# A change to a kernel

A Trainium2 kernel in raw Bass. Each change is traced through the code before it is run; then its result is given, and at the end why.

## The inputs

From the reference program:

~~~python
kernel_name = 'mk_gnn_preln_d1_gnn_r8_954763'
_drawn_inputs = setup_inputs
def setup_inputs(seed: int=0):
    np.random.seed(seed)
    _w = jnp.asarray
    def _rec_inputs():
        import jax
        import jax.numpy as jnp
        _gk = jax.random.key(seed)
        x = -0.000202 + 1 * jax.random.normal(jax.random.fold_in(_gk, 1), (12500, 128), jnp.float32)
        src = jax.random.randint(jax.random.fold_in(_gk, 2), (400000,), 0, 12500, jnp.int32)
        dst = jax.random.randint(jax.random.fold_in(_gk, 3), (400000,), 0, 12500, jnp.int32)
        _o = jnp.argsort(dst, stable=True)
        src = src[_o]
        dst = dst[_o]
        return (x, src, dst)
    x, src, dst = _rec_inputs()
    def _L0_gnn_setup():
        import jax, jax.numpy as jnp
        import numpy as np
        N_NODES = 6250
        N_EDGES = 100000
        DIM = 128
        BN_EPS = 1e-05
        key = jax.random.key(seed)
        ks = jax.random.split(key, 12)
        d = DIM
        s = 1.0 / np.sqrt(d)
        x = jax.random.normal(ks[0], (N_NODES, d), dtype=jnp.float32)
        edge_index = jax.random.randint(ks[1], (2, N_EDGES), 0, N_NODES, dtype=jnp.int64)
        W_msg = jax.random.uniform(ks[2], (d, d), jnp.float32, -s, s)
        b_msg = jax.random.uniform(ks[3], (d,), jnp.float32, -s, s)
        sa = 1.0 / np.sqrt(2 * d)
        W_att = jax.random.uniform(ks[4], (2 * d, 1), jnp.float32, -sa, sa)
        b_att = jax.random.uniform(ks[5], (1,), jnp.float32, -sa, sa)
        W_ih = jax.random.uniform(ks[6], (3 * d, d), jnp.float32, -s, s)
        b_ih = jax.random.uniform(ks[7], (3 * d,), jnp.float32, -s, s)
        W_hh = jax.random.uniform(ks[8], (3 * d, d), jnp.float32, -s, s)
        b_hh = jax.random.uniform(ks[9], (3 * d,), jnp.float32, -s, s)
        gamma = jnp.ones((d,), jnp.float32)
        beta = jnp.zeros((d,), jnp.float32)
        return {'x': x, 'edge_index': edge_index, 'W_msg': W_msg, 'b_msg': b_msg, 'W_att': W_att, 'b_att': b_att, 'W_ih': W_ih, 'b_ih': b_ih, 'W_hh': W_hh, 'b_hh': b_hh, 'gamma': gamma, 'beta': beta}
    _L0_gnn_all = _L0_gnn_setup()
    _L0_gnn_in = {k: v for k, v in _L0_gnn_all.items() if k in ('W_msg', 'b_msg', 'W_att', 'b_att', 'W_ih', 'b_ih', 'W_hh', 'b_hh', 'gamma', 'beta')}
    del _L0_gnn_all
    return {'x': x, 'src': src, 'dst': dst, 'L0_gnn_W_msg': _L0_gnn_in['W_msg'], 'L0_gnn_b_msg': _L0_gnn_in['b_msg'], 'L0_gnn_W_att': _L0_gnn_in['W_att'], 'L0_gnn_b_att': _L0_gnn_in['b_att'], 'L0_gnn_W_ih': _L0_gnn_in['W_ih'], 'L0_gnn_b_ih': _L0_gnn_in['b_ih'], 'L0_gnn_W_hh': _L0_gnn_in['W_hh'], 'L0_gnn_b_hh': _L0_gnn_in['b_hh'], 'L0_gnn_gamma': _L0_gnn_in['gamma'], 'L0_gnn_beta': _L0_gnn_in['beta']}
def setup_inputs(seed=0):
    import zlib
    import numpy as np
    out = dict(_drawn_inputs(seed))
    spreads = {'L0_gnn_gamma': (1.0, 0.2), 'L0_gnn_beta': (0.0, 0.1)}
    factors = {'L0_gnn_b_ih': 4.688, 'L0_gnn_b_hh': 4.889}
    for name, (base, spread) in spreads.items():
        noise = np.random.default_rng([zlib.crc32(name.encode()), seed]).standard_normal(out[name].shape)
        drawn = base * np.exp(spread * noise) if base else spread * noise
        out[name] = jnp.asarray(drawn.astype(out[name].dtype))
    for name, factor in factors.items():
        out[name] = (out[name] * factor).astype(out[name].dtype)
    return out
~~~

## The kernel

This version passes the check below. Parts that the changes do not touch are left out, as marked.

~~~python
from contextlib import ExitStack
import concourse.bass as bass
from concourse import mybir
F32 = mybir.dt.float32
I32 = mybir.dt.int32
U32 = mybir.dt.uint32
ALU = mybir.AluOpType
ACT = mybir.ActivationFunctionType
# ... lines 9 to 15 stand in the diff
EPS = 1e-5
BOUNDED = "node ids and counts of blocks: 0 to the number of nodes by their definition"
def up(n, m):
# ... lines 19 to 24 stand in the diff
    return (turn, b - k) if b >= k else (turn - 1, b - k + PER_TURN)
def wait_reuse(engine, semaphore, times):
    if not (isinstance(times, int) and times == 0):
        engine.wait_ge(semaphore, times)
def gnn_program(nc, x, src, dst, W_msg, b_msg, W_att, b_att, W_ih, b_ih, W_hh, b_hh, gamma, beta, out):
    NODES, D = x.shape
    EDGES = src.shape[0]
    assert D == P and EDGES % P == 0
    TILES = EDGES // P
    ROWS = next(r for r in range(P, 0, -1) if TILES % r == 0)
    COLS = TILES // ROWS
    STEPS = up(TILES, SLOTS)
    TURNS = STEPS // SLOTS
    EXTRA = up((NODES - 1) // P, SLOTS)
# ... lines 39 to 45 stand in the diff
    LAST = NODES - (CHUNKS - 1) * CHUNK
    FULL_TURNS = (CHUNKS - 1) // PER_TURN
# ... lines 48 to 53 stand in the diff
    ex_starts_dram = nc.dram_tensor("extra_starts", (EXTRA, 1), I32, kind="Internal").ap()
    def width_of(c):
        return LAST if isinstance(c, int) and c == CHUNKS - 1 else CHUNK
    with ExitStack() as ctx:
        def sb(name, shape, dt=F32):
            return ctx.enter_context(nc.sbuf_tensor(name, shape, dt))
        def sem(name):
            return ctx.enter_context(nc.semaphore(name))
        def sems(name, n):
            return [sem(f"{name}{i}") for i in range(n)]
        ident = sb("ident", [P, P])
        ones = sb("ones", [P, P])
        before = sb("before", [P, P])
        lane = sb("lane", [P, P])
        lane_p = sb("lane_p", [P, 1])
        eps = sb("eps", [P, 1])
        w_table = sb("w_table", [P, ROW])
        w_att_dst = sb("w_att_dst", [P, 1])
        w_att_dst_wide = sb("w_att_dst_wide", [P, P])
# ... lines 73 to 80 left out
        src_cols = sb("src_cols", [P, STEPS + EXTRA + SLOTS])
        dst_cols = sb("dst_cols", [P, STEPS + EXTRA])
        records = sb("records", [1, TURNS + EXTRA_TURNS, REC], I32)
        agg = sb("agg", [P, PAD])
        region = sb("region", [P, max(PAD, CHUNKS * CHUNK)])
        dst_score = region[:, 0:PAD]
# ... lines 87 to 103 left out
        xbuf = sb("xbuf", [P, 4, TPC, P])
        zbuf = sb("zbuf", [P, 2, TPC, P])
        hbuf = sb("hbuf", [P, 2, CHUNK])
        rows_out = sb("rows_out", [P, 2, TPC, ROW])
        stats = sb("stats", [P, 2, TPC, 6])
        mv = sb("mv", [P, 2, TPC, 2])
        std = sb("std", [P, 2, TPC])
        rstd = sb("rstd", [P, 2, TPC])
        edge_int = sb("edge_int", [ROWS, 4, 2, P], I32)
# ... lines 113 to 120 stand in the diff
        t_blk = sb("t_blk", [P, P])
        n_blk = sb("n_blk", [P, P])
        bn_all = sb("bn_all", [P, BLOCKS, 6])
        bn_mv = sb("bn_mv", [P, 2])
        bn = sb("bn", [P, 4])
# ... lines 126 to 134 stand in the diff
        firsts_loaded = sem("firsts_loaded")
        records_loaded = sem("records_loaded")
        consts_made = sem("consts_made")
        waits_passed = sem("waits_passed")
        wide_made = sem("wide_made")
# ... lines 140 to 145 left out
        agg_zeroed = sem("agg_zeroed")
        x_loaded = sems("x_loaded", 4)
        edges_loaded = sems("edges_loaded", 4)
        stats_done = sems("stats_done", 2)
# ... lines 150 to 156 stand in the diff
        score_summed = sem("score_summed")
        rows_done = sems("rows_done", 2)
        score_done = sem("score_done")
        table_stored = sems("table_stored", 2)
        h_stored = sems("h_stored", 2)
# ... lines 162 to 174 stand in the diff
        ex_counts_summed = sem("ex_counts_summed")
# ... lines 176 to 182 left out
        ex_idx_first = sem("ex_idx_first")
# ... lines 184 to 191 left out
        d_done = sem("d_done")
# ... lines 193 to 199 stand in the diff
        y_turned = sems("y_turned", 2)
        o_done = sems("o_done", 4)
        o_stored = sems("o_stored", 4)
        def record(turn, engine):
            _, values = nc.values_load_multi_w_load_instructions(
                records[0:1, bass.ds(turn, 1), 0:SLOTS + 1].rearrange("o t r -> o (t r)"), engines=[engine],
                min_val=0, max_val=NODES, skip_runtime_bounds_check_because=BOUNDED)
            return values
# ... lines 208 to 215 left out
        @block.sync
# ... lines 217 to 223 stand in the diff
                else:
                    for j, n in tiles_of(LAST):
                        sp.dma_start(xbuf[0:n, b, j, :], x[c * CHUNK + j * P:c * CHUNK + j * P + n, :]
                                     ).then_inc(x_loaded[b], 16)
# ... lines 228 to 234 left out
            def store_h(turn, b):
                c = PER_TURN * turn + b
                sp.wait_ge(h_done[b % 2], uses(turn, b, 2) + 1)
                sp.dma_start(hT_dram[:, bass.ds(c * CHUNK, width_of(c))], hbuf[:, b % 2, 0:width_of(c)]
                             ).then_inc(h_stored[b % 2], 16)
            def store_rows(turn, b):
                c = PER_TURN * turn + b
                sp.wait_ge(rows_done[b % 2], uses(turn, b, 2) + 1)
                if width_of(c) == CHUNK:
                    sp.dma_start(table[bass.ds(c * CHUNK, CHUNK), :].rearrange("(t p) d -> p t d", p=P),
                                 rows_out[:, b % 2, :, :]).then_inc(table_stored[b % 2], 16)
                else:
                    for j, n in tiles_of(LAST):
                        sp.dma_start(table[c * CHUNK + j * P:c * CHUNK + j * P + n, :],
                                     rows_out[0:n, b % 2, j, :]).then_inc(table_stored[b % 2], 16)
# ... lines 250 to 264 stand in the diff
                    load_edges(0, b)
            sp.dma_start(w_table[:, 0:D], W_msg).then_inc(table_consts, 16)
            sp.dma_start(w_table[:, D:ROW], W_att[0:D, :]).then_inc(table_consts, 16)
            sp.dma_start(w_att_dst[:, :], W_att[D:2 * D, :]).then_inc(table_consts, 16)
# ... lines 269 to 275 left out
            whole = TILES // SLOTS
# ... lines 277 to 290 left out
            for g in range(3):
                sp.dma_start(b_gates[:, g:g + 1], b_ih[g * P:(g + 1) * P].rearrange("(d o) -> d o", o=1)
                             ).then_inc(gru_consts, 16)
                sp.dma_start(b_gates[:, 3 + g:4 + g], b_hh[g * P:(g + 1) * P].rearrange("(d o) -> d o", o=1)
# ... lines 295 to 301 stand in the diff
                sp.wait_ge(ex_made, 1)
# ... lines 303 to 306 left out
            sp.wait_ge(h_stored[0], 16 * (CHUNKS // 2 + 1))
            sp.wait_ge(h_stored[1], 16 * (CHUNKS // 2))
# ... lines 309 to 331 left out
        def _(pool):
# ... lines 333 to 337 left out
            nc.gpsimd.iota(lane_p[:, :], [[0, 1]], base=0, channel_multiplier=1,
                           allow_small_or_imprecise_dtypes=True).then_inc(consts_made, 1)
            pool.wait_ge(consts_made, 5)
            nc.gpsimd.affine_select(out=ident[:, :], in_=ones[:, :], compare_op=ALU.is_equal, fill=0.0, base=0,
                                    pattern=[[1, P]], channel_multiplier=-1).then_inc(consts_made, 1)
            nc.gpsimd.affine_select(out=before[:, :], in_=ones[:, :], compare_op=ALU.is_gt, fill=0.0, base=0,
                                    pattern=[[1, P]], channel_multiplier=-1).then_inc(consts_made, 1)
# ... lines 345 to 365 stand in the diff
                    row_ring[:, j, :], None, table,
                    bass.IndirectOffsetOnAxis(ap=idx_ring[:, j:j + 1], axis=0)).then_inc(gathered[j], 16)
# ... lines 368 to 380 stand in the diff
            pool.wait_ge(more_totalled, 2)
            with any_extra(pool, ENGINE.Pool):
                pool.wait_ge(ex_idx_made, 1)
                for i, edges in enumerate((src, dst)):
                    nc.gpsimd.indirect_dma_start(
                        ex_int[0:EXTRA, i, :], None, edges.rearrange("(t e) -> t e", e=P),
                        bass.IndirectOffsetOnAxis(ap=ex_idx[0:EXTRA, :], axis=0)).then_inc(ex_gathered, 16)
                pool.wait_ge(ex_idx_first, SLOTS)
                with pool.Fori(TURNS, TURNS + EXTRA_TURNS) as turn:
                    steps(turn)
        @block.scalar
        def _(act):
            def iteration(turn, b):
# ... lines 394 to 429 stand in the diff
                iteration(0, b)
# ... lines 431 to 451 stand in the diff
                                     ).then_inc(r_done, 1)
                nc.scalar.activation(z_blk[:, 0:w], ps[:, 7, Z_SUM][:, 0:w], ACT.Sigmoid, bias=b_rz[:, 1:2]
                                     ).then_inc(z_gate_done, 1)
            def gru_n(c, w):
                act.wait_ge(u_done, c + 1)
                nc.scalar.activation(n_blk[:, 0:w], t_blk[:, 0:w], ACT.Tanh, bias=b_gates[:, 2:3]).then_inc(n_done, 1)
# ... lines 458 to 474 stand in the diff
            with any_extra(act, ENGINE.Activation):
                act.wait_ge(ex_kept, 1)
                for j in range(SLOTS):
                    nc.scalar.copy(idx_ring[:, j:j + 1], src_cols[:, STEPS + j:STEPS + j + 1]).then_inc(ex_idx_first, 1)
                act.wait_ge(ex_records, 16)
                with act.Fori(TURNS, TURNS + EXTRA_TURNS) as turn:
                    starts = record(turn, ENGINE.Activation)
# ... lines 482 to 498 stand in the diff
            gru_rz(BLOCKS - 1, LAST_BLOCK)
            gru_n(BLOCKS - 1, LAST_BLOCK)
            act.wait_ge(bn_line, 1)
            nc.scalar.activation(bn[:, 0:1], bn_mv[:, 1:2], ACT.Sqrt, bias=eps[:, 0:1]).then_inc(bn_std, 1)
            act.wait_ge(bn_line, 5)
            def scale_step(turn, b):
# ... lines 505 to 507 left out
                nc.scalar.activation(hbuf[:, r, 0:w], agg[:, bass.ds(c * CHUNK, w)], ACT.Identity,
                                     bias=bn[:, 3:4], scale=bn[:, 2:3]).then_inc(y_done[r], 1)
# ... lines 510 to 516 left out
        def _(dve):
# ... lines 518 to 521 left out
                dve.wait_ge(dve_line, line[0])
# ... lines 523 to 538 stand in the diff
                        last = nc.vector.bn_aggr(mv[0:n, r, j, :], stats[0:n, r, j, :])
# ... lines 540 to 556 stand in the diff
                                rows_out[:, r, 2 * half:2 * half + 2, :],
                                ps[:, 2 + 2 * r + half, :].rearrange("p (t d) -> p t d", t=2)[:, :, 0:ROW],
                                b_table[:, :].unsqueeze(1).broadcast_to((P, 2, ROW)), ALU.add)
                    else:
                        for j, n in tiles_of(LAST):
# ... lines 562 to 571 stand in the diff
                                    ).then_inc(wide_made, 1)
            for b in range(1, PER_TURN):
                iteration(0, b)
# ... lines 575 to 581 stand in the diff
            link(nc.vector.tensor_scalar(more_i[:, :], more_i[:, :], P.bit_length() - 1, None, ALU.arith_shift_right))
            link(nc.vector.tensor_copy(more_f[:, :], more_i[:, :]))
            nc.vector.tensor_reduce(more_row[:, :], more_f[:, :], AX_X, ALU.add).then_inc(more_counted, 1)
# ... lines 585 to 595 left out
            nc.vector.tensor_tensor(b_rz[:, :], b_gates[:, 0:2], b_gates[:, 3:5], ALU.add).then_inc(gates_kept, 1)
            for g in range(2):
                dve.wait_ge(gates_turned, g + 1)
                nc.vector.tensor_copy(gates[:, 3 * g:3 * g + 3, :],
# ... lines 600 to 618 stand in the diff
                nc.vector.scalar_tensor_tensor(out=t_blk[:, 0:w], in0=ps[:, 7, H_N][:, 0:w], scalar=b_gates[:, 5:6],
                                               in1=r_blk[:, 0:w], op0=ALU.add, op1=ALU.mult).then_inc(t_done, 1)
# ... lines 621 to 623 left out
            def gru_new(c, w):
                dve.wait_ge(n_done, c + 1)
                dve.wait_ge(h_loaded, 16 * (c + 1))
                new = agg[:, bass.ds(c * P, w)]
                nc.vector.tensor_tensor(t_blk[:, 0:w], h_blk[:, 0:w], n_blk[:, 0:w], ALU.subtract).then_inc(d_done, 1)
                dve.wait_ge(d_done, c + 1)
                nc.vector.tensor_tensor(t_blk[:, 0:w], z_blk[:, 0:w], t_blk[:, 0:w], ALU.mult).then_inc(e_done, 1)
                dve.wait_ge(e_done, c + 1)
                nc.vector.tensor_tensor(new, n_blk[:, 0:w], t_blk[:, 0:w], ALU.add).then_inc(new_done, 1)
                dve.wait_ge(new_done, c + 1)
                nc.vector.bn_stats(bn_all[:, bass.ds(c, 1), :].rearrange("p o s -> p (o s)"), new
                                   ).then_inc(block_free, 1)
            blocks_through = dve.alloc_register("dve_blocks_through")
            dve.reg_mov(blocks_through, 0)
# ... lines 638 to 662 stand in the diff
                dve.wait_ge(prefix_summed, 1)
                link(nc.vector.tensor_copy(row_before[:, :], ps[0:ROWS, 7, 0:1]))
                link(nc.vector.tensor_scalar(more_sum[:, :], more_sum[:, :], row_before[:, 0:1], None, ALU.add))
# ... lines 666 to 717 left out
            def out_step(turn, b):
                c, r = PER_TURN * turn + b, b % 2
                dve.wait_ge(y_turned[r], uses(turn, b, 2) + 1)
                wait_reuse(dve, o_stored[b], 16 * turn)
                if width_of(c) == CHUNK:
                    last = nc.vector.tensor_tensor(xbuf[:, b, :, :], ps[:, r, :].rearrange("p (t d) -> p t d", d=D),
                                                   x_again[:, bass.ds(c * TPC, TPC), :], ALU.add)
                else:
                    for j, n in tiles_of(LAST):
# ... lines 727 to 734 stand in the diff
                for b in range(PER_TURN):
# ... lines 736 to 738 left out
        def _(pe):
# ... lines 740 to 770 stand in the diff
            for b in range(1, PER_TURN):
                iteration(0, b)
# ... lines 773 to 779 stand in the diff
            pe.wait_ge(rows_done[0], CHUNKS // 2 + 1)
            pe.wait_ge(rows_done[1], CHUNKS // 2)
# ... lines 782 to 785 left out
            for g in range(2):
                for i in range(3):
                    last = nc.tensor.transpose(ps[:, 5 + g, i * P:(i + 1) * P], gates_nat[:, 3 * g + i, :], ident[:, :])
                last.then_inc(gates_turned, 1)
            pe.wait_ge(gates_kept, 3)
            pe.wait_ge(more_totalled, 2)
# ... lines 792 to 802 stand in the diff
                pe.wait_ge(block_free, c + 1)
                a, h = agg[:, bass.ds(c * P, w)], h_blk[:, 0:w]
# ... lines 805 to 810 left out
            blocks_through = pe.alloc_register("pe_blocks_through")
# ... lines 812 to 814 left out
            with pe.Fori(1, TURNS) as turn:
                _, (complete,) = nc.values_load_multi_w_load_instructions(
                    records[0:1, bass.ds(turn, 1), READY:READY + 1].rearrange("o t r -> o (t r)"),
                    engines=[ENGINE.PE], min_val=0, max_val=NODES, skip_runtime_bounds_check_because=BOUNDED)
                for j in range(SLOTS):
# ... lines 820 to 826 stand in the diff
                pe.wait_ge(prefix_made, 1)
                nc.tensor.matmul(ps[0:ROWS, 7, 0:1], before[0:ROWS, 0:ROWS], more_sum[:, COLS - 1:COLS],
# ... lines 829 to 834 left out
                for i in range(2):
                    last = nc.tensor.transpose(ps[:, 6, i * P:i * P + EXTRA], ex_f[0:EXTRA, i, :],
# ... lines 837 to 845 left out
            def back_step(turn, b):
                c, r = PER_TURN * turn + b, b % 2
                pe.wait_ge(y_done[r], uses(turn, b, 2) + 1)
                if not isinstance(turn, int) or c >= 2:
                    t2, b2 = back(turn, b, 2)
# ... lines 851 to 878 left out
~~~

## The check

Each version is built for the chip and then run in the instruction-level simulator with its race detector on. The run must end, and the outputs must be finite and agree with the reference within bounds. A version can fail by a data race, a semaphore race, a deadlock, NaN or inf, wrong values, a read of memory that it has not written, or a refusal by the build. The simulator fills memory that was never written with NaN and refuses most reads of bytes that still belong to an earlier tile. The race detector takes semaphore waits and drains, with what follows from them, as order. Queue order serves between TensorE's matmuls and transposes, except in the row-tile case below; on another engine it does not order a compute instruction's write after an earlier compute instruction's read, whatever the distance. It also counts as data races, when nothing orders them, two engines on one PSUM bank and 32-partition quadrant, reads included; two matmuls from different row tiles of one tiling mode into one bank and quadrant; and two Pool instructions in which different Q7 cores both read or both write the same 16 partitions, the cores being counted from each operand's start partition. A wait on an engine's compute instruction covers its earlier compute instructions. Most reads of SBUF or PSUM bytes last written under another tensor's name are refused, padding included.

## Change 1, to the kernel above

~~~diff
--- before.py
+++ after.py
@@ -9,7 +9,9 @@
 AX_X = mybir.AxisListType.X
 ENGINE = mybir.EngineType
 P = 128
-SLOTS = 8
+SLOTS = 16
+RING = 4
+LAG = 2
 CHUNK = 512
 TPC = CHUNK // P
 PER_TURN = 4
@@ -19,6 +21,8 @@
     return -(-n // m) * m
 def tiles_of(width):
     return [(j, min(P, width - j * P)) for j in range(-(-width // P))]
+def earlier(turn, j, k):
+    return (j - k, turn + 1) if j >= k else (j - k + SLOTS, turn)
 def uses(turn, b, ring):
     return turn * (PER_TURN // ring) + b // ring
 def back(turn, b, k):
@@ -39,7 +43,7 @@
     EXTRA_TURNS = EXTRA // SLOTS
     assert EXTRA <= P and 0 < TILES % SLOTS
     ROW = D + 1
-    REC = 12
+    REC = SLOTS + 4
     READY = SLOTS
     PAD = NODES + P
     CHUNKS = -(-NODES // CHUNK)
@@ -48,6 +52,7 @@
     assert (CHUNKS - 1) % PER_TURN == 0 and FULL_TURNS > 1
     assert COLS == CHUNKS
     BLOCKS = -(-NODES // P)
+    X_PARTS = CHUNKS // 5
     LAST_BLOCK = NODES - (BLOCKS - 1) * P
     table = nc.dram_tensor("node_table", (NODES, ROW), F32, kind="Internal").ap()
     hT_dram = nc.dram_tensor("hT_spill", (P, NODES), F32, kind="Internal").ap()
@@ -113,8 +118,8 @@
         edge_f = sb("edge_f", [ROWS, 2, 2, P])
         idx_ring = sb("idx_ring", [P, SLOTS], U32)
         row_ring = sb("row_ring", [P, SLOTS, ROW])
-        gate_ring = sb("gate_ring", [P, SLOTS, P])
-        mask_ring = sb("mask_ring", [P, SLOTS, P])
+        gate_ring = sb("gate_ring", [P, RING, P])
+        mask_ring = sb("mask_ring", [P, RING, P])
         h_blk = sb("h_blk", [P, P])
         r_blk = sb("r_blk", [P, P])
         z_blk = sb("z_blk", [P, P])
@@ -126,9 +131,8 @@
         ps = ctx.enter_context(nc.psum_tensor("ps", [P, 8, 512], F32))
         def ps_rows(b, j):
             return ps[:, 2 + 2 * b + j // 2, (j % 2) * 256:(j % 2) * 256 + ROW]
-        BANKS = 4
         def ps_slot(j):
-            return ps[:, j % BANKS, 0:P]
+            return ps[:, j % RING, 0:P]
         R_SUM, Z_SUM, I_N, H_N = (slice(g * P, (g + 1) * P) for g in range(4))
         table_consts = sem("table_consts")
         gru_consts = sem("gru_consts")
@@ -150,7 +154,8 @@
         mv_done = sems("mv_done", 2)
         std_done = sems("std_done", 2)
         rstd_done = sems("rstd_done", 2)
-        z_done = sems("z_done", 4)
+        z_first_done = sems("z_first_done", 4)
+        z_rest_done = sems("z_rest_done", 4)
         z_turned = sems("z_turned", 2)
         h_done = sems("h_done", 2)
         rows_summed = sems("rows_summed", 2)
@@ -162,13 +167,12 @@
         edges_made = sems("edges_made", 2)
         edges_turned = sem("edges_turned")
         edges_kept = sem("edges_kept")
-        idx_first = sem("idx_first")
-        idx_ready = sems("idx_ready", SLOTS)
+        idx_ready = sems("idx_ready", SLOTS // RING)
         gathered = sems("gathered", SLOTS)
-        gate_ready = sems("gate_ready", SLOTS)
         mask_ready = sems("mask_ready", SLOTS)
         summed = sems("summed", SLOTS)
-        added = sems("added", SLOTS)
+        gates_ready = sem("gates_ready")
+        steps_added = sem("steps_added")
         prefix_made = sem("prefix_made")
         prefix_summed = sem("prefix_summed")
         ex_counted = sem("ex_counted")
@@ -193,7 +197,7 @@
         e_done = sem("e_done")
         new_done = sem("new_done")
         agg_complete = sem("agg_complete")
-        x_back = sems("x_back", CHUNKS // 5)
+        x_back = sem("x_back")
         bn_line = sem("bn_line")
         bn_std = sem("bn_std")
         y_done = sems("y_done", 2)
@@ -217,7 +221,8 @@
         def _(sp):
             def load_x(turn, b):
                 c = PER_TURN * turn + b
-                wait_reuse(sp, z_done[b], turn)
+                wait_reuse(sp, z_first_done[b], turn)
+                wait_reuse(sp, z_rest_done[b], turn)
                 if width_of(c) == CHUNK:
                     sp.dma_start(xbuf[:, b, :, :], x[bass.ds(c * CHUNK, CHUNK), :].rearrange("(t p) d -> p t d", p=P)
                                  ).then_inc(x_loaded[b], 16)
@@ -250,15 +255,14 @@
             def iteration(turn, b):
                 c = PER_TURN * turn + b
                 known = isinstance(turn, int)
-                if not known or c + 3 < CHUNKS:
-                    ahead = (turn, b + 3) if b + 3 < PER_TURN else (turn + 1, b + 3 - PER_TURN)
-                    load_x(*ahead)
-                if not known or 0 <= c - 1 < CHUNKS:
-                    store_h(*back(turn, b, 1))
                 if not known or c + 2 < CHUNKS:
                     load_edges(*((turn, b + 2) if b + 2 < PER_TURN else (turn + 1, b + 2 - PER_TURN)))
+                if not known or c + 3 < CHUNKS:
+                    load_x(*((turn, b + 3) if b + 3 < PER_TURN else (turn + 1, b + 3 - PER_TURN)))
                 if not known or 0 <= c - 2 < CHUNKS:
-                    store_rows(*back(turn, b, 2))
+                    store_h(*back(turn, b, 2))
+                if not known or 0 <= c - 3 < CHUNKS:
+                    store_rows(*back(turn, b, 3))
             for b in range(3):
                 load_x(0, b)
                 if b < 2:
@@ -295,7 +299,7 @@
                              ).then_inc(gru_consts, 16)
             sp.dma_start(gamma_c[:, :], gamma.rearrange("(d o) -> d o", o=1)).then_inc(gru_consts, 16)
             sp.dma_start(beta_c[:, :], beta.rearrange("(d o) -> d o", o=1)).then_inc(gru_consts, 16)
-            for c in range(CHUNKS - 1 - PER_TURN, CHUNKS + 2):
+            for c in range(CHUNKS - 1 - PER_TURN, CHUNKS + 3):
                 iteration(c // PER_TURN, c % PER_TURN)
             sp.wait_ge(more_totalled, 2)
             with any_extra(sp, ENGINE.SP):
@@ -345,21 +349,33 @@
             nc.gpsimd.memset(src_cols[:, TILES:], 0.0).then_inc(consts_made, 1)
             nc.gpsimd.memset(dst_cols[:, TILES:], -1.0).then_inc(consts_made, 1)
             nc.gpsimd.memset(records[:, TURNS - 1:, :], NODES).then_inc(consts_made, 1)
-            def normalise(turn, b):
-                c = PER_TURN * turn + b
-                pool.wait_ge(rstd_done[b % 2], uses(turn, b, 2) + 1)
-                wait_reuse(pool, z_turned[b % 2], uses(turn, b, 2))
-                pool.sem_inc(waits_passed, 1)
-                for j, n in tiles_of(width_of(c)):
-                    last = nc.gpsimd.tensor_scalar(zbuf[0:n, b % 2, j, :], xbuf[0:n, b, j, :], mv[0:n, b % 2, j, 0:1],
-                                                   rstd[0:n, b % 2, j:j + 1], ALU.subtract, ALU.mult)
-                last.then_inc(z_done[b], 1)
+            def iteration(turn, b):
+                c = PER_TURN * turn + b
+                known = isinstance(turn, int)
+                if not known or c < CHUNKS:
+                    pool.wait_ge(edges_loaded[b], 32 * (turn + 1))
+                    wait_reuse(pool, edges_turned, max(c - 1, 0) if known else c - 1)
+                    pool.sem_inc(waits_passed, 1)
+                    nc.gpsimd.tensor_copy(edge_f[:, b % 2, 0, :], edge_int[:, b, 0, :])
+                    nc.gpsimd.tensor_scalar(edge_f[:, b % 2, 1, :], edge_int[:, b, 1, :], edge_int[:, b, 1, 0:1], None,
+                                            ALU.subtract).then_inc(edges_made[b % 2], 1)
+                    width = CHUNK if width_of(c) == CHUNK else PAD - (CHUNKS - 1) * CHUNK
+                    nc.gpsimd.memset(agg[:, bass.ds(c * CHUNK, width)], 0.0).then_inc(agg_zeroed, 1)
+                if not known or 0 <= c - 1 < CHUNKS:
+                    t1, b1 = back(turn, b, 1)
+                    r1, n = b1 % 2, tiles_of(width_of(c - 1))[0][1]
+                    pool.wait_ge(rstd_done[r1], uses(t1, b1, 2) + 1)
+                    wait_reuse(pool, z_turned[r1], uses(t1, b1, 2))
+                    pool.sem_inc(waits_passed, 1)
+                    nc.gpsimd.tensor_scalar(zbuf[0:n, r1, 0, :], xbuf[0:n, b1, 0, :], mv[0:n, r1, 0, 0:1],
+                                            rstd[0:n, r1, 0:1], ALU.subtract, ALU.mult).then_inc(z_first_done[b1], 1)
             for b in range(PER_TURN):
-                normalise(0, b)
+                iteration(0, b)
             with pool.Fori(1, FULL_TURNS) as turn:
                 for b in range(PER_TURN):
-                    normalise(turn, b)
-            normalise(FULL_TURNS, 0)
+                    iteration(turn, b)
+            for b in range(2):
+                iteration(FULL_TURNS, b)
             last_stores = 16 * (CHUNKS // 2 + len(tiles_of(LAST)))
             def gather(j):
                 nc.gpsimd.indirect_dma_start(
@@ -368,13 +384,13 @@
             def steps(turn):
                 for j in range(SLOTS):
                     pool.wait_ge(table_stored[0], last_stores)
-                    pool.wait_ge(idx_ready[j], turn)
+                    pool.wait_ge(idx_ready[j // RING], turn + 1)
                     pool.wait_ge(summed[j], turn)
                     gather(j)
             pool.wait_ge(table_stored[0], last_stores)
             pool.wait_ge(table_stored[1], 16 * (CHUNKS // 2))
             for j in range(SLOTS):
-                pool.wait_ge(idx_first, j + 1)
+                pool.wait_ge(idx_ready[j // RING], 1)
                 gather(j)
             with pool.Fori(1, TURNS) as turn:
                 steps(turn)
@@ -394,36 +410,32 @@
                 c = PER_TURN * turn + b
                 known = isinstance(turn, int)
                 r = b % 2
-                if not known or c < CHUNKS:
-                    n = len(tiles_of(width_of(c)))
-                    act.wait_ge(mv_done[r], uses(turn, b, 2) + 1)
-                    nc.scalar.activation(std[:, r, 0:n], mv[:, r, 0:n, 1], ACT.Sqrt, bias=eps[:, 0:1]
-                                         ).then_inc(std_done[r], 1)
                 if not known or 0 <= c - 2 < CHUNKS:
-                    d, w = c - 2, width_of(c - 2)
+                    w = width_of(c - 2)
+                    act.wait_ge(z_turned[r], uses(turn, b, 2))
+                    if not known or c >= 4:
+                        act.wait_ge(h_stored[r], 16 * (uses(turn, b, 2) - 1))
+                        act.wait_ge(rows_summed[r], uses(turn, b, 2) - 1)
+                    nc.scalar.activation(hbuf[:, r, 0:w], ps[:, r, 0:w], ACT.Relu).then_inc(h_done[r], 1)
+                if not known or 0 <= c - 3 < CHUNKS:
+                    d, w = c - 3, width_of(c - 3)
                     act.wait_ge(score_summed, d + 1)
                     nc.scalar.activation(dst_score[:, bass.ds(d * CHUNK, w)], ps[:, 6, 0:w], ACT.Identity,
                                          bias=b_att_all[:, 0:1]).then_inc(score_done, 1)
+                if not known or 0 <= c - 2 < CHUNKS:
+                    d = c - 2
                     act.wait_ge(edges_turned, d + 1)
                     for i, cols in enumerate((src_cols, dst_cols)):
                         last = nc.scalar.copy(cols[:, 0:TILES].rearrange("e (p c) -> e c p", c=COLS)[:, bass.ds(d, 1), :],
                                               ps[:, 7, i * P:i * P + ROWS].unsqueeze(1))
                     last.then_inc(edges_kept, 1)
                 if not known or c < CHUNKS:
-                    w = width_of(c)
-                    act.wait_ge(z_turned[r], uses(turn, b, 2) + 1)
+                    n = len(tiles_of(width_of(c)))
+                    act.wait_ge(mv_done[r], uses(turn, b, 2) + 1)
                     if not known or c >= 2:
-                        act.wait_ge(h_stored[r], 16 * uses(turn, b, 2))
-                        act.wait_ge(rows_summed[r], uses(turn, b, 2))
-                    nc.scalar.activation(hbuf[:, r, 0:w], ps[:, r, 0:w], ACT.Relu).then_inc(h_done[r], 1)
-                    piece = CHUNK if w == CHUNK else PAD - (CHUNKS - 1) * CHUNK
-                    if piece == CHUNK:
-                        nc.scalar.mul(agg[:, bass.ds(c * CHUNK, CHUNK)].rearrange("p (t d) -> p t d", d=P),
-                                      ones[:, :].unsqueeze(1).broadcast_to((P, TPC, P)), 0.0).then_inc(agg_zeroed, 1)
-                    else:
-                        for a in range(c * CHUNK, PAD, P):
-                            last = nc.scalar.mul(agg[:, a:min(a + P, PAD)], ones[:, 0:min(P, PAD - a)], 0.0)
-                        last.then_inc(agg_zeroed, 1)
+                        act.wait_ge(rstd_done[r], uses(turn, b, 2))
+                    nc.scalar.activation(std[:, r, 0:n], mv[:, r, 0:n, 1], ACT.Sqrt, bias=eps[:, 0:1]
+                                         ).then_inc(std_done[r], 1)
             act.wait_ge(consts_made, 10)
             act.wait_ge(table_consts, 16 * 5)
             for b in range(PER_TURN):
@@ -431,21 +443,25 @@
             with act.Fori(1, FULL_TURNS) as turn:
                 for b in range(PER_TURN):
                     iteration(turn, b)
-            for b in range(3):
+            for b in range(PER_TURN):
                 iteration(FULL_TURNS, b)
             nc.scalar.mul(dst_score[:, NODES:PAD], ones[:, 0:PAD - NODES], 0.0).then_inc(score_done, 1)
             act.wait_ge(edges_kept, COLS)
-            for j in range(SLOTS):
-                nc.scalar.copy(idx_ring[:, j:j + 1], src_cols[:, j:j + 1]).then_inc(idx_first, 1)
+            for q in range(SLOTS // RING):
+                nc.scalar.copy(idx_ring[:, q * RING:(q + 1) * RING], src_cols[:, q * RING:(q + 1) * RING]
+                               ).then_inc(idx_ready[q], 1)
             act.wait_ge(records_made, 1)
             act.wait_ge(score_done, CHUNKS + 1)
             def gate(turn, j, start):
                 act.wait_ge(gathered[j], 16 * (turn + 1))
-                nc.scalar.copy(idx_ring[:, j:j + 1], src_cols[:, bass.ds((turn + 1) * SLOTS + j, 1)]
-                               ).then_inc(idx_ready[j], 1)
-                wait_reuse(act, mask_ready[j], turn)
-                nc.scalar.activation(gate_ring[:, j, :], dst_score[:, bass.ds(start, P)], ACT.Sigmoid,
-                                     bias=row_ring[:, j, D:ROW]).then_inc(gate_ready[j], 1)
+                if j % RING == RING - 1:
+                    first = j + 1 - RING
+                    nc.scalar.copy(idx_ring[:, first:j + 1], src_cols[:, bass.ds((turn + 1) * SLOTS + first, RING)]
+                                   ).then_inc(idx_ready[j // RING], 1)
+                k, times = earlier(turn, j, RING)
+                wait_reuse(act, mask_ready[k], times)
+                nc.scalar.activation(gate_ring[:, j % RING, :], dst_score[:, bass.ds(start, P)], ACT.Sigmoid,
+                                     bias=row_ring[:, j, D:ROW]).then_inc(gates_ready, 1)
             def gru_rz(c, w):
                 act.wait_ge(gru_summed, c + 1)
                 nc.scalar.activation(r_blk[:, 0:w], ps[:, 7, R_SUM][:, 0:w], ACT.Sigmoid, bias=b_rz[:, 0:1]
@@ -458,17 +474,14 @@
             blocks_through = act.alloc_register("act_blocks_through")
             act.reg_mov(blocks_through, 0)
             act.wait_ge(gates_kept, 3)
-            starts = record(0, ENGINE.Activation)
-            for j in range(SLOTS):
-                gate(0, j, starts[j])
-            with act.Fori(1, TURNS) as turn:
+            with act.Fori(0, TURNS) as turn:
                 starts = record(turn, ENGINE.Activation)
                 for j in range(SLOTS):
                     gate(turn, j, starts[j])
-                    if j == 4:
+                    if j == SLOTS // 2 - 2:
                         with act.If_lt(blocks_through, starts[READY]):
                             gru_rz(act.snap(blocks_through, min_val=0, max_val=BLOCKS - 2), P)
-                    if j == 6:
+                    if j == SLOTS // 2 + 2:
                         with act.If_lt(blocks_through, starts[READY]):
                             gru_n(act.snap(blocks_through, min_val=0, max_val=BLOCKS - 2), P)
                             act.reg_add(blocks_through, blocks_through, 1)
@@ -482,17 +495,17 @@
                     for j in range(SLOTS):
                         gate(turn, j, starts[j])
             act.wait_ge(agg_complete, 1)
-            for k in range(len(x_back)):
+            for k in range(X_PARTS):
                 a = k * 5 * CHUNK
                 if a + 5 * CHUNK <= NODES:
                     act.dma_start(x_again[:, k * 5 * TPC:(k + 1) * 5 * TPC, :],
-                                  x[a:a + 5 * CHUNK, :].rearrange("(t p) d -> p t d", p=P)).then_inc(x_back[k], 32)
+                                  x[a:a + 5 * CHUNK, :].rearrange("(t p) d -> p t d", p=P)).then_inc(x_back, 16)
                 else:
                     whole = NODES // P
                     act.dma_start(x_again[:, k * 5 * TPC:whole, :],
-                                  x[a:whole * P, :].rearrange("(t p) d -> p t d", p=P)).then_inc(x_back[k], 16)
+                                  x[a:whole * P, :].rearrange("(t p) d -> p t d", p=P)).then_inc(x_back, 16)
                     act.dma_start(x_again[0:NODES - whole * P, whole, :], x[whole * P:NODES, :]
-                                  ).then_inc(x_back[k], 16)
+                                  ).then_inc(x_back, 16)
             with act.Fori(act.snap(blocks_through, min_val=0, max_val=BLOCKS - 2), BLOCKS - 1) as c:
                 gru_rz(c, P)
                 gru_n(c, P)
@@ -523,16 +536,15 @@
             def iteration(turn, b):
                 c = PER_TURN * turn + b
                 known = isinstance(turn, int)
-                r = b % 2
                 if not known or c < CHUNKS:
-                    tiles = tiles_of(width_of(c))
+                    tiles, r = tiles_of(width_of(c)), b % 2
                     dve.wait_ge(x_loaded[b], 16 * (turn + (1 if width_of(c) == CHUNK else len(tiles))))
                     for j, n in tiles:
                         last = nc.vector.bn_stats(stats[0:n, r, j, :], xbuf[0:n, b, j, :])
                     last.then_inc(stats_done[r], 1)
                     if not known or c >= 2:
                         t2, b2 = back(turn, b, 2)
-                        dve.wait_ge(z_done[b2], t2 + 1)
+                        dve.wait_ge(z_first_done[b2], t2 + 1)
                     dve.wait_ge(stats_done[r], uses(turn, b, 2) + 1)
                     dve.sem_inc(waits_passed, 1)
                     for j, n in tiles:
@@ -540,17 +552,24 @@
                     last.then_inc(mv_done[r], 1)
                 if not known or 0 <= c - 1 < CHUNKS:
                     t1, b1 = back(turn, b, 1)
-                    r1 = b1 % 2
-                    dve.wait_ge(edges_loaded[b1], 32 * (t1 + 1))
-                    wait_reuse(dve, edges_turned, max(c - 2, 0) if known else c - 2)
-                    nc.vector.tensor_copy(edge_f[:, r1, 0, :], edge_int[:, b1, 0, :])
-                    nc.vector.tensor_scalar(edge_f[:, r1, 1, :], edge_int[:, b1, 1, :], edge_int[:, b1, 1, 0:1], None,
-                                            ALU.subtract).then_inc(edges_made[r1], 1)
-                if not known or 0 <= c - 2 < CHUNKS:
-                    d = c - 2
-                    dve.wait_ge(rows_summed[r], uses(turn, b, 2))
+                    r1, tiles = b1 % 2, tiles_of(width_of(c - 1))
+                    dve.wait_ge(std_done[r1], uses(t1, b1, 2) + 1)
+                    nc.vector.reciprocal(rstd[:, r1, 0:len(tiles)], std[:, r1, 0:len(tiles)]
+                                         ).then_inc(rstd_done[r1], 1)
+                    dve.wait_ge(rstd_done[r1], uses(t1, b1, 2) + 1)
+                    wait_reuse(dve, z_turned[r1], uses(t1, b1, 2))
+                    dve.sem_inc(waits_passed, 1)
+                    for j, n in tiles[1:]:
+                        last = nc.vector.tensor_scalar(zbuf[0:n, r1, j, :], xbuf[0:n, b1, j, :],
+                                                       mv[0:n, r1, j, 0:1], rstd[0:n, r1, j:j + 1],
+                                                       ALU.subtract, ALU.mult)
+                    last.then_inc(z_rest_done[b1], 1)
+                if not known or 0 <= c - 3 < CHUNKS:
+                    t3, b3 = back(turn, b, 3)
+                    d, r = c - 3, b3 % 2
+                    dve.wait_ge(rows_summed[r], uses(t3, b3, 2) + 1)
                     if not known or d >= 2:
-                        dve.wait_ge(table_stored[r], 16 * (uses(turn, b, 2) - 1))
+                        dve.wait_ge(table_stored[r], 16 * uses(t3, b3, 2))
                     if width_of(d) == CHUNK:
                         for half in range(2):
                             last = nc.vector.tensor_tensor(
@@ -562,10 +581,6 @@
                             last = nc.vector.tensor_tensor(rows_out[0:n, r, j, :], ps_rows(r, j)[0:n, :],
                                                            b_table[0:n, :], ALU.add)
                     last.then_inc(rows_done[r], 1)
-                if not known or c < CHUNKS:
-                    n = len(tiles_of(width_of(c)))
-                    dve.wait_ge(std_done[r], uses(turn, b, 2) + 1)
-                    nc.vector.reciprocal(rstd[:, r, 0:n], std[:, r, 0:n]).then_inc(rstd_done[r], 1)
             iteration(0, 0)
             dve.wait_ge(table_consts, 16 * 5)
             nc.vector.tensor_scalar(w_att_dst_wide[:, :], ones[:, :], w_att_dst[:, 0:1], None, ALU.mult
@@ -575,7 +590,7 @@
             with dve.Fori(1, FULL_TURNS) as turn:
                 for b in range(PER_TURN):
                     iteration(turn, b)
-            for b in range(3):
+            for b in range(PER_TURN):
                 iteration(FULL_TURNS, b)
             dve.wait_ge(firsts_loaded, 32)
             link(nc.vector.tensor_tensor(more_i[:, :], last_i[:, :], first_i[:, :], ALU.subtract))
@@ -600,19 +615,17 @@
                                       ps[:, 5 + g, 0:3 * P].rearrange("p (g d) -> p g d", d=P)).then_inc(gates_kept, 1)
             nc.vector.memset(bn[:, 0:4], 0.0).then_inc(block_free, 1)
             def mask(turn, j):
-                dve.wait_ge(gate_ready[j], turn + 1)
-                wait_reuse(dve, summed[j], turn)
+                dve.wait_ge(gates_ready, turn * SLOTS + (j + 1))
+                k, times = earlier(turn, j, RING)
+                wait_reuse(dve, summed[k], times)
                 nc.vector.scalar_tensor_tensor(
-                    out=mask_ring[:, j, :], in0=lane[:, :], scalar=dst_cols[:, bass.ds(turn * SLOTS + j, 1)],
-                    in1=gate_ring[:, j, :], op0=ALU.is_equal, op1=ALU.mult).then_inc(mask_ready[j], 1)
+                    out=mask_ring[:, j % RING, :], in0=lane[:, :], scalar=dst_cols[:, bass.ds(turn * SLOTS + j, 1)],
+                    in1=gate_ring[:, j % RING, :], op0=ALU.is_equal, op1=ALU.mult).then_inc(mask_ready[j], 1)
             def add(turn, j, start):
                 dve.wait_ge(summed[j], turn + 1)
-                if j:
-                    dve.wait_ge(added[j - 1], turn + 1)
-                else:
-                    wait_reuse(dve, added[SLOTS - 1], turn)
+                dve.wait_ge(steps_added, turn * SLOTS + j)
                 window = agg[:, bass.ds(start, P)]
-                nc.vector.tensor_tensor(window, ps_slot(j), window, ALU.add).then_inc(added[j], 1)
+                nc.vector.tensor_tensor(window, ps_slot(j), window, ALU.add).then_inc(steps_added, 1)
             def gru_tu(c, w):
                 dve.wait_ge(r_done, c + 1)
                 dve.wait_ge(z_gate_done, c + 1)
@@ -638,25 +651,21 @@
             dve.wait_ge(agg_zeroed, CHUNKS)
             dve.wait_ge(edges_kept, COLS)
             dve.wait_ge(records_made, 1)
-            starts = record(0, ENGINE.DVE)
-            for j in range(SLOTS):
-                mask(0, j)
-                if j:
-                    add(0, j - 1, starts[j - 1])
-            add(0, SLOTS - 1, starts[SLOTS - 1])
-            with dve.Fori(1, TURNS) as turn:
+            with dve.Fori(0, TURNS) as turn:
                 starts = record(turn, ENGINE.DVE)
                 for j in range(SLOTS):
                     mask(turn, j)
-                    if j:
-                        add(turn, j - 1, starts[j - 1])
-                    if j == 5:
+                    if j >= LAG:
+                        add(turn, j - LAG, starts[j - LAG])
+                    if j == SLOTS // 2:
                         with dve.If_lt(blocks_through, starts[READY]):
                             gru_tu(dve.snap(blocks_through, min_val=0, max_val=BLOCKS - 2), P)
-                add(turn, SLOTS - 1, starts[SLOTS - 1])
-                with dve.If_lt(blocks_through, starts[READY]):
-                    gru_new(dve.snap(blocks_through, min_val=0, max_val=BLOCKS - 2), P)
-                    dve.reg_add(blocks_through, blocks_through, 1)
+                    if j == SLOTS // 2 + 4:
+                        with dve.If_lt(blocks_through, starts[READY]):
+                            gru_new(dve.snap(blocks_through, min_val=0, max_val=BLOCKS - 2), P)
+                            dve.reg_add(blocks_through, blocks_through, 1)
+                for j in range(SLOTS - LAG, SLOTS):
+                    add(turn, j, starts[j])
             with any_extra(dve, ENGINE.DVE):
                 nc.vector.tensor_tensor_scan(more_sum[:, :], ones[0:ROWS, 0:COLS], more_f[:, :], 0.0, ALU.mult, ALU.add
                                              ).then_inc(prefix_made, 1)
@@ -727,8 +736,7 @@
                         last = nc.vector.tensor_tensor(xbuf[0:n, b, j, :], ps[0:n, r, j * P:(j + 1) * P],
                                                        x_again[0:n, c * TPC + j, :], ALU.add)
                 last.then_inc(o_done[b], 1)
-            for k in range(len(x_back)):
-                dve.wait_ge(x_back[k], 32)
+            dve.wait_ge(x_back, 16 * (X_PARTS + 1))
             for b in range(PER_TURN):
                 out_step(0, b)
             with dve.Fori(1, FULL_TURNS) as turn:
@@ -740,31 +748,35 @@
             def iteration(turn, b):
                 c = PER_TURN * turn + b
                 known = isinstance(turn, int)
-                r = b % 2
-                if not known or c < CHUNKS:
-                    pe.wait_ge(z_done[b], turn + 1)
-                    wait_reuse(pe, h_done[r], uses(turn, b, 2))
-                    for j, n in tiles_of(width_of(c)):
-                        last = nc.tensor.transpose(ps[:, r, j * P:j * P + n], zbuf[0:n, r, j, :], ident[0:n, 0:n])
-                    last.then_inc(z_turned[r], 1)
+                t1, b1 = back(turn, b, 1)
+                t2, b2 = back(turn, b, 2)
                 if not known or 0 <= c - 1 < CHUNKS:
-                    t1, b1 = back(turn, b, 1)
-                    d, r1, w = c - 1, b1 % 2, width_of(c - 1)
+                    r1 = b1 % 2
+                    pe.wait_ge(z_first_done[b1], t1 + 1)
+                    pe.wait_ge(z_rest_done[b1], t1 + 1)
+                    wait_reuse(pe, h_done[r1], uses(t1, b1, 2))
+                    for j, n in tiles_of(width_of(c - 1)):
+                        last = nc.tensor.transpose(ps[:, r1, j * P:j * P + n], zbuf[0:n, r1, j, :], ident[0:n, 0:n])
+                    last.then_inc(z_turned[r1], 1)
+                if not known or 0 <= c - 2 < CHUNKS:
+                    r2, w = b2 % 2, width_of(c - 2)
+                    pe.wait_ge(h_done[r2], uses(t2, b2, 2) + 1)
+                    wait_reuse(pe, score_done, c - 2)
+                    nc.tensor.matmul(ps[:, 6, 0:w], w_att_dst_wide[:, :], hbuf[:, r2, 0:w],
+                                     start=True, stop=True).then_inc(score_summed, 1)
+                if not known or 0 <= c - 1 < CHUNKS:
                     pe.wait_ge(edges_made[r1], uses(t1, b1, 2) + 1)
-                    wait_reuse(pe, edges_kept, d)
+                    wait_reuse(pe, edges_kept, c - 1)
                     for i in range(2):
                         last = nc.tensor.transpose(ps[:, 7, i * P:i * P + ROWS], edge_f[:, r1, i, :],
                                                    ident[0:ROWS, 0:ROWS])
                     last.then_inc(edges_turned, 1)
-                    pe.wait_ge(h_done[r1], uses(t1, b1, 2) + 1)
-                    wait_reuse(pe, score_done, d)
-                    nc.tensor.matmul(ps[:, 6, 0:w], w_att_dst_wide[:, :], hbuf[:, r1, 0:w],
-                                     start=True, stop=True).then_inc(score_summed, 1)
-                    wait_reuse(pe, rows_done[r1], uses(t1, b1, 2))
+                if not known or 0 <= c - 2 < CHUNKS:
+                    wait_reuse(pe, rows_done[r2], uses(t2, b2, 2))
                     for j, n in tiles_of(w):
-                        last = nc.tensor.matmul(ps_rows(r1, j)[0:n, :], hbuf[:, r1, j * P:j * P + n], w_table[:, :],
+                        last = nc.tensor.matmul(ps_rows(r2, j)[0:n, :], hbuf[:, r2, j * P:j * P + n], w_table[:, :],
                                                 start=True, stop=True)
-                    last.then_inc(rows_summed[r1], 1)
+                    last.then_inc(rows_summed[r2], 1)
             pe.wait_ge(consts_made, 10)
             iteration(0, 0)
             pe.wait_ge(wide_made, 1)
@@ -773,7 +785,7 @@
             with pe.Fori(1, FULL_TURNS) as turn:
                 for b in range(PER_TURN):
                     iteration(turn, b)
-            for b in range(2):
+            for b in range(3):
                 iteration(FULL_TURNS, b)
             pe.wait_ge(edges_kept, COLS)
             pe.wait_ge(score_done, CHUNKS)
@@ -792,11 +804,11 @@
             pe.wait_ge(records_made, 1)
             def scatter(turn, j):
                 pe.wait_ge(mask_ready[j], turn + 1)
-                if j >= BANKS:
-                    pe.wait_ge(added[j - BANKS], turn + 1)
-                else:
-                    wait_reuse(pe, added[j - BANKS + SLOTS], turn)
-                nc.tensor.matmul(ps_slot(j), row_ring[:, j, 0:D], mask_ring[:, j, :],
+                if j >= RING:
+                    pe.wait_ge(steps_added, turn * SLOTS + (j + 1 - RING))
+                elif not isinstance(turn, int):
+                    pe.wait_ge(steps_added, turn * SLOTS - (RING - 1 - j))
+                nc.tensor.matmul(ps_slot(j), row_ring[:, j, 0:D], mask_ring[:, j % RING, :],
                                  start=True, stop=True).then_inc(summed[j], 1)
             def gru(c, w):
                 pe.wait_ge(h_loaded, 16 * (c + 1))
@@ -820,7 +832,7 @@
                     scatter(turn, j)
                     if j == 1:
                         with pe.If_lt(blocks_through, complete):
-                            pe.wait_ge(added[SLOTS - 1], turn)
+                            pe.wait_ge(steps_added, turn * SLOTS)
                             gru(pe.snap(blocks_through, min_val=0, max_val=BLOCKS - 2), P)
                             pe.reg_add(blocks_through, blocks_through, 1)
             with any_extra(pe, ENGINE.PE):
~~~

### Trace

1. The diff, hunk by hunk.
   - Constants: SLOTS 16, RING 4, LAG 2, `earlier`; REC is `SLOTS + 4`; X_PARTS.
   - Buffers: gate and mask rings have 4 slots, `row_ring` and `idx_ring` 16, `ps_slot` uses banks 0-3.
   - Semaphores: `z_done` splits in two, `idx_ready` becomes 4, `gates_ready`, `steps_added` and `x_back` are single.
   - SP: `iteration` is reordered, stores lag by 2 and 3, tail to c=27.
   - Pool: takes `edge_f`, agg zeroing and z tile 0, and waits on grouped indices.
   - ACT: relu of c-2, score of c-3, edges of c-2, std last; grouped index copies; gate loop from 0; x_back.
   - DVE: reciprocal and z tiles 1.. for c-1, rows for c-3; mask, add, GRU positions.
   - PE: transposes c-1, score and rows c-2; scatter waits.

2. Shapes. TILES=3125, ROWS=125, COLS=25, STEPS=3136, TURNS=196, EXTRA=112 (at most 128), EXTRA_TURNS=7, CHUNKS=25, LAST=212, FULL_TURNS=6, BLOCKS=98. 3125 % 16 = 5, so the assert holds. Per partition `row_ring` adds 4128 B, gate and mask rings drop 4096, `idx_ring` adds 32, the column buffers add 96 and 64, and `records` falls from 404·48=19392 to 203·80=16240. The sum shrinks. Semaphores grow by 5 by the printed hunks.

3. DVE phase 1, c=6: bn_stats writes `stats[0]`. Its last reader was bn_aggr of chunk 4, and `dve.wait_ge(rstd_done[r1]...)` in iteration 5 waits on a later DVE instruction, so it is covered. bn_aggr writes `mv[0]`; its readers were Pool (`z_first_done` of chunk 4), ACT (`std_done` of 4, waited in iteration 5) and DVE's own `tiles[1:]` of chunk 4. Queue order does not serve for that last one, but `stats_done[r] >= 4` is raised after those reads. All three are ordered.

4. rstd of c-1=5 overwrites chunk 3's. Pool's read of chunk 3 precedes its `z_first_done` for 4, already waited; DVE's read precedes the stats wait of 6. std: ACT for c=6 waits `rstd_done[0] >= 3`, the reciprocal of chunk 4. Tail c=25: reciprocal and z of 24 run; `tiles[1:]` is the single 84-row tile, so `last` exists and increments.

5. zbuf and xbuf. Both writers wait `z_turned[r1] >= (c-1)//2`, which is chunk c-3 transposed. They write disjoint tiles. PE waits both z semaphores. `load_x` waits both for `turn`, and `z_rest_done` also follows bn_stats. Mv and rstd reach Pool through `rstd_done`.

6. edge_f on Pool, c=2: `edges_turned >= 1` means chunk 0 has left slot 0. Both Pool operands start at partition 0, so the cores keep the same partitions. PE waits `edges_made` on the second instruction, which covers the copy. Is an int32 `[P,1]` scalar legal on Pool? The Trainium skill states mixed scalar dtypes for the Vector engine (its page on DVE scalar operands) and does not say for GpSimd; values stay below 2^24 either way. Some doubt remains. Pool touches no PSUM.

7. agg zeroing: 24 pieces of 512 and one of 12628-12288=340, giving 25 increments for `agg_zeroed >= CHUNKS`. The full PAD is written.

8. ACT, c=6: relu of 4 waits `z_turned[0] >= 3`, `h_stored[0] >= 32` (chunks 0, 2) and `rows_summed[0] >= 2`, so hbuf slot 0 is free. Score of 3 waits `score_summed >= 4`. Edges of 4 wait 5. The tail of four reaches c=27, scoring chunk 24.

9. PE, c=6: transpose of 5 waits `h_done[1] >= 2` (chunk 3 read). Score of 4 waits `score_done >= 4`. Edges of 5 wait `edges_kept >= 5`. Rows of 4 wait `rows_done[0] >= 2`. Each PSUM bank is drained before its rewrite. DVE rows of 3 wait `table_stored[1] >= 16`, chunk 1 stored. The tail to c=26 covers rows 24, and DVE's to c=27.

10. Could the five queues form a cycle? ACT c needs PE c-1, DVE c and SP c-2. DVE c needs ACT c-1, Pool c-1, PE c-1 and SP c-2. Pool c needs DVE c, PE c-1 and SP c-2. PE c needs Pool c, DVE c and ACT c. SP c needs Pool c, DVE c and ACT c, while SP loaded x(c) at c-3. Within one c the order DVE, Pool, ACT, PE, SP resolves, so there is no cycle. SP's middle loop is left out; its printed tail starts at c=20 and stores 24 at c=26 and c=27. `load_edges` is also left out.

11. Index ring: the first copies give `idx_ready[q]=1`. At j=3 ACT has waited `gathered[0..3]` and copies four indices, count `turn+2`; Pool for turn t waits t+1. The last turn reads columns 3136..3151, below 3264. Pool also waits `summed[j]`, which follows ACT's bias read through gate and mask.

12. Rings. `earlier(t,5,4)` is (1,t+1), and `earlier(t,1,4)` is (13,t), both four steps back. Gate waits that mask; mask waits that matmul. At turn 0 these waits are for 0 where j is below 4. Scatter j=5 waits `16t+2`, add 1 done; j=1 waits `16t-2`, add 13 of the previous turn. Both name bank 1.

13. Adds: add j waits `steps_added >= 16t+j`, so overlapping windows are serial. Mask j needs summed j-4, whose matmul needs add j-8, issued before since LAG is 2. Both drain adds close the turn: `range(14,16)`. Gates have one incrementing engine, so the shared count is exact.

14. GRU: PE after scatter 1 waits `steps_added >= 16t`. ACT rz is after gate 6, DVE tu after mask 8 and add 6, ACT n after gate 10, DVE new after mask 12 and add 10. Gate 8 needs rz, which needs only PE; mask 12 needs n, which needs tu at DVE's j=8. No cycle. Blocks below READY should lie before this turn's windows. ACT and DVE now test READY at turn 0, while the printed PE loop starts at 1: READY of turn 0 must be 0. Its writer is left out. Record 0's 17 values were already loaded before the change, and sorted destinations starting near node 0 give zero complete blocks.

15. The last turn starts at tile 3120 in both versions, so the READY entry there faces the same nodes, near 97. x_back: four full parts plus two pieces is 6 DMAs, 96, exactly `16 * (X_PARTS + 1)`; only the total is waited.

16. Registers: each `record` on ACT and DVE now holds 17 values instead of 9. No limit is printed, so a builder refusal stays possible.

17. Weighing: no printed access is left unordered. The riskiest new one is DVE's bn_aggr write of `mv` after its own `tiles[1:]` reads, closed by `dve.wait_ge(stats_done[r], uses(turn, b, 2) + 1)`. Remaining doubts are the Pool int32 scalar, register count and READY at turn 0. The forecast is a pass.

Verdict before the run: it passes the check (chance of passing: 75 in 100).

### Result

The version failed with a data race.

~~~text
RaceCondition: Single-core race (core 0)
READ(ones) without proper synchronization with prior op WRITE(ones) which is Pool instruction #7, but this READ is only synchronized with Pool instructions through #4.
Prior Instruction I-420 :  PL Memset out=[dt.float32@ones_set:[[128, 128], [1, 128]]] mode=Const constant=1065353216  update:S[consts_made]++1
Current Instruction I-1593 : DVE TensorScalarPtr wait:S[table_consts]>=80 out=[dt.float32@w_att_dst_wide_set:[[128, 128], [1, 128]]] in=[dt.float32@ones_set:[[128, 128], [1, 128]], dt.float32@w_att_dst_set:[[1, 128], [1, 1]]] op0=AluOpType.mult reverse0=False op1=AluOpType.bypass reverse1=False apply_transpose=False is_tensor_scalar_addr=False is_scalar_tensor_tensor=False is_tensor_tensor_scan=False negate_second_output=False  update:S[wide_made]++1
~~~

## Trying a fix

The message says that DVE I-1593, the `tensor_scalar` making `w_att_dst_wide`, reads `ones` while ordered only after Pool instruction #4; the Memset I-420 that writes it is #7. The read waits for `table_consts` at 80, which says nothing of that memset. Before the change, `iteration(0, 0)` on DVE ended with `dve.wait_ge(std_done[r], ...)`, and ACT raises `std_done` only after `act.wait_ge(consts_made, 10)`. The change moved that wait and the reciprocal into the `c - 1` branch, which chunk 0 skips, so the inherited order vanished. A repair must order DVE after the constants. Waiting directly for all ten increments beside the `table_consts` wait does so without moving the pipeline, and also covers later DVE reads of `ones` and `lane`. ACT and PE already wait for ten.

~~~diff
--- before.py
+++ after.py
@@ -584,4 +584,5 @@
             iteration(0, 0)
             dve.wait_ge(table_consts, 16 * 5)
+            dve.wait_ge(consts_made, 10)
             nc.vector.tensor_scalar(w_att_dst_wide[:, :], ones[:, :], w_att_dst[:, 0:1], None, ALU.mult
                                     ).then_inc(wide_made, 1)
~~~

All ten increments of `consts_made` come from Pool before its first `iteration`, so the wait covers Memset #7 and needs nothing from DVE; no cycle arises. It adds no semaphore and no storage. The fault came early in the run, so a later one could still be hidden: READY at turn 0, or order that a left-out line used to inherit from a moved wait. The printed waits for rings, banks and statistics hold, which makes a pass likelier. Chance of passing: 77 in 100.

The patched version passed the check.

The passing run confirms that one direct wait on `consts_made` closes the reported race and that no second fault that the check finds lay behind it, READY at turn 0 included; the patched version was not run on a chip. The patch cures the fault and keeps the whole change. That all ten increments precede Pool's first `iteration` rests partly on left-out lines. It gives up only the freedom to start this `tensor_scalar`, and the DVE instructions behind it, before every Pool constant is made. No printed place needs the same mend.

## Why change 1 failed

The rule comes from the check: a read on one engine must be ordered after the write on another by semaphore waits or what follows from them. A count of finished DMAs gives no order after a Pool memset unless the engine that issued them was itself ordered after it, by a wait or a drain or what follows from them, when it issued them. Before the change, DVE inherited the order through ACT's `std_done`.

On a chip the engines synchronise only through semaphores, as the Trainium skill's architecture overview says, so DVE could read unfinished `ones` and corrupt the score weights. The memset is likely done by the time five DMAs land, but nothing guarantees it (not run).

The trace in hindsight. No step visited the start of the DVE program. Step 3 opened DVE at c=6, where the waits are plentiful, and the tail was run, but never c=0 with the lines that follow `iteration(0, 0)`. Step 1 listed "reciprocal and z tiles 1.. for c-1", and step 10 even wrote that DVE c needs ACT c-1. Neither asked what the removed same-chunk wait on `std_done` had been covering. Listing the DVE waits up to the first read of `ones` gives `x_loaded[0]`, `stats_done[0]` and `table_consts`, while ACT and PE both print `wait_ge(consts_made, 10)`.

Step 17's "no printed access is left unordered" is therefore false. Its riskiest access, bn_aggr on `mv`, was properly ordered. Step 14 is also wrong that record 0's 17 values were already loaded before the change: with `SLOTS = 8` the call `record(0, ...)` loaded 9, as step 16 counts. The ring, byte and semaphore counts of steps 2, 11, 12 and 15 recount correctly. The doubts over the int32 Pool scalar, the 17 record values and READY at turn 0 came to nothing: the patched version contains all three and passed.

To carry over. When a software-pipelined stage is shifted by one chunk, list the waits that the first trip loses and check every one-time read placed just after that trip, constants from another engine above all, since it may have been ordered only through the moved wait.
